# A change to a kernel

A Trainium2 kernel in raw Bass. Each change is traced through the code before it is run; then its result is given, and at the end why.

## The inputs

From the reference program:

~~~python
kernel_name = 'mk_hybrid_d2_jaxref_r8_0ae144'
~~~

The reference program's inputs, by name, type and shape:

~~~text
L0_attn_a_hidden_states: float32 [8, 256, 256]
L0_attn_a_Wq: float32 [2048, 256]
L0_attn_a_Wk: float32 [2048, 256]
L0_attn_a_Wv: float32 [2048, 256]
L0_attn_a_Wg: float32 [2048, 256]
L0_attn_a_Wo: float32 [256, 2048]
L0_attn_a_Ws1: float32 [16, 256]
L0_attn_a_Ws2: float32 [1024, 16]
L0_attn_a_bs2: float32 [1024]
L0_attn_a_g_norm_weight: float32 [128]
L0_attn_b_norm_w: float32 [256]
L0_attn_b_in_proj_w: float32 [3072, 256]
L0_attn_b_in_proj_b: float32 [3072]
L0_attn_b_conv_w: float32 [1536, 1, 4]
L0_attn_b_conv_b: float32 [1536]
L0_attn_b_x_proj_w: float32 [3096, 1536]
L0_attn_b_x_proj_b: float32 [3096]
L0_attn_b_A_log: float32 [24]
L0_attn_b_log2_alpha_base: float32 [24]
L0_attn_b_log2_beta: float32 [24]
L0_attn_b_surprise_ema: float32 [24]
L0_attn_b_out_proj_w: float32 [256, 1536]
L0_attn_b_out_proj_b: float32 [256]
L0_attn_b_res_gate: float32 [1]
L0_ffn_w_gate_up: float32 [2048, 256]
L0_ffn_w_proj: float32 [256, 1024]
L1_attn_a_qkv: float32 [256, 768]
L1_attn_a_o_proj: float32 [256, 256]
L1_attn_a_gamma: float32 [256]
L1_attn_a_beta: float32 [256]
L1_attn_b_w_q: float32 [256, 2048]
L1_attn_b_w_kv: float32 [256, 1024]
L1_attn_b_w_dense: float32 [2048, 256]
L1_ffn_gate_w: float32 [64, 256]
L1_ffn_w1: float32 [64, 176, 256]
L1_ffn_w2: float32 [64, 256, 176]
L1_ffn_w3: float32 [64, 176, 256]
L1_ffn_sw1: float32 [352, 256]
L1_ffn_sw2: float32 [256, 352]
L1_ffn_sw3: float32 [352, 256]
~~~

## The kernel

This version passes the check below. Parts that the changes do not touch are left out, as marked.

~~~python
from contextlib import ExitStack
import concourse.bass as bass
from concourse import mybir
F32 = mybir.dt.float32
BF16 = mybir.dt.bfloat16
F32R = mybir.dt.float32r
U32 = mybir.dt.uint32
I32 = mybir.dt.int32
ALU = mybir.AluOpType
ACT = mybir.ActivationFunctionType
AX = mybir.AxisListType
P = 128
BATCH, SEQ, D = 8, 256, 256
TILES = BATCH * SEQ // P
# ... lines 15 to 20 left out
class Steps:
    def __init__(self, engine, sem):
        self.engine, self.sem, self.base, self.n, self.first = engine, sem, 0, 0, 0
    def mark(self, instruction):
        instruction.then_inc(self.sem, 1)
        self.n += 1
        return self.n
    def wait(self, n):
        self.engine.wait_ge(self.sem, self.base + n)
    def done(self, instruction):
        self.wait(self.mark(instruction))
# ... lines 32 to 60 left out
        self.nc, self.layer, self.stack, self.sems = nc, layer, ExitStack(), []
# ... lines 62 to 68 left out
    def sb(self, name, shape, dt=F32):
        return self.stack.enter_context(self.nc.sbuf_tensor(f"{self.layer}_{name}", shape, dt))
    def ps(self, name, shape, dt=F32):
        return self.stack.enter_context(self.nc.psum_tensor(f"{self.layer}_{name}", shape, dt))
    def sem(self, name):
        self.sems.append(self.nc.alloc_semaphore(name=f"{self.layer}_{name}"))
        return self.sems[-1]
# ... lines 76 to 78 left out
        self.hidden, self.add, self.y_added = hidden, add, y_added
        self.rounds, self.tiles, self.chunks = rounds, tiles, chunks
# ... lines 81 to 84 left out
        self.ident = s.sb("ident", [P, P])
# ... lines 86 to 89 left out
def setup_block(nc, g, a, x_in, load=None):
    with Scope(nc, "setup") as s:
        loaded, made, own = s.sem("x_loaded"), s.sem("constants_made"), s.sem("pool_steps")
        with nc.Block() as block:
            @block.sync
            def _(sp):
                for h in range(4):
                    t = slice(h * TILES // 4, (h + 1) * TILES // 4)
                    sp.dma_start(g.x[:, t, :], x_in.rearrange("b (u p) d -> p (b u) d", p=P)[:, t, :]).then_inc(loaded, 16)
                sp.dma_start(g.ssm_norm_w[:], a["norm_wT"]).then_inc(loaded, 16)
                sp.dma_start(g.gamma[:], a["gammaT"]).then_inc(loaded, 16)
                sp.dma_start(g.beta[:], a["betaT"]).then_inc(loaded, 16)
                if load:
                    load(sp)
                sp.wait_ge(loaded, 7 * 16)
            @block.gpsimd
            def _(pool):
                st = Steps(pool, own)
                st.mark(nc.gpsimd.memset(g.ones[:], 1.0))
                st.mark(nc.gpsimd.memset(g.ident[:], 0.0))
                st.done(nc.gpsimd.memset(g.minus_half[:], -0.5))
                nc.gpsimd.affine_select(out=g.ident[:], in_=g.ident[:], compare_op=ALU.not_equal, fill=1.0,
                                        base=0, pattern=[[-1, P]], channel_multiplier=1).then_inc(made, 1)
                nc.gpsimd.affine_select(out=g.upper[:], in_=g.ones[:], compare_op=ALU.is_ge, fill=0.0,
                                        base=0, pattern=[[1, P]], channel_multiplier=-1).then_inc(made, 1)
                pool.wait_ge(made, 2)
NT = TILES // 2
# ... lines 117 to 122 stand in the diff
        xr = None if keep is not None else [s.sb(f"xr{i}", [P, D]) for i in range(ring)]
# ... lines 124 to 130 stand in the diff
            return keep[:, t, :] if keep is not None else xr[t % ring][:]
        with nc.Block() as block:
            @block.sync
            def _(sp):
                if load:
                    load(sp)
            @block.vector
            def _(dve):
                st = Steps(dve, dve_steps)
# ... lines 140 to 143 left out
                def variance(h):
# ... lines 145 to 156 left out
                    V.tensor_scalar(mean[:, c], mean[:, c], 0.5, None, ALU.mult).then_inc(var_ready, 1)
                def apply(h):
                    r = both if second is not None else rstd
                    dve.wait_ge(rstd_ready, h + 1)
                    for t in range(h * NT, (h + 1) * NT):
                        if keep is None:
                            wait(dve, turned, t - ring + 1)
                        V.tensor_scalar(normed(t), g.x[:, t, :], mean[:, t:t + 1], r[:, t:t + 1],
                                        ALU.subtract, ALU.mult).then_inc(xr_ready, 1)
                collect(0)
                variance(0)
                collect(1)
# ... lines 169 to 174 stand in the diff
                    make(pool)
                st = Steps(pool, pool_steps)
                G = nc.gpsimd
                half = g.minus_half[:, 0:NT]
                def scales(h):
                    c = slice(h * NT, (h + 1) * NT)
                    pool.wait_ge(var_ready, h + 1)
                    if second is None:
                        G.tensor_tensor(rstd[:, c], ve[:, c], half, ALU.pow).then_inc(rstd_ready, 1)
                        return
                    st.done(G.tensor_tensor(rstd[:, c], ve[:, c], half, ALU.pow))
                    st.done(G.tensor_tensor(ratio[:, c], rstd[:, c], rstd[:, c], ALU.mult))
                    st.done(G.tensor_tensor(ratio[:, c], ratio[:, c], shift[:, c], ALU.mult))
                    st.done(G.tensor_scalar(ratio[:, c], ratio[:, c], second, None, ALU.add))
                    st.done(G.tensor_tensor(rstd2[:, c], ratio[:, c], half, ALU.pow))
                    G.tensor_tensor(both[:, c], rstd[:, c], rstd2[:, c], ALU.mult).then_inc(rstd_ready, 1)
# ... lines 191 to 203 stand in the diff
                    pe.wait_ge(xr_ready, t + 1)
                    wait(pe, stored, (t - ring + 1) * KD)
                    for k in range(KD):
                        last = nc.tensor.transpose(ps[t % ring][:, k, :], normed(t)[:, k * P:(k + 1) * P], g.ident[:])
                    last.then_inc(turned, 1)
            @block.scalar
            def _(act):
                for t in range(TILES):
                    act.wait_ge(turned, t + 1)
                    if scale is None:
                        nc.scalar.activation(g.xT[:, :, t * P:(t + 1) * P], ps[t % ring][:], ACT.Copy).then_inc(stored, KD)
                        continue
                    for k in range(KD):
                        nc.scalar.activation(g.xT[:, k, t * P:(t + 1) * P], ps[t % ring][:, k, :], ACT.Identity,
                                             scale=scale[:, k:k + 1],
                                             bias=0.0 if bias is None else bias[:, k:k + 1]).then_inc(stored, 1)
                act.wait_ge(stored, TILES * KD)
def wait(engine, sem, value):
    if not (isinstance(value, int) and value <= 0):
        engine.wait_ge(sem, value)
# ... lines 224 to 228 left out
HA, DA, MA = 16, 128, 64
PAIRS = HA // 2
CLAMP = 32.0
PAIR_W = 2 * 4 * DA
def attn_a_layer(nc, g, a):
    with Scope(nc, "attn_a") as s:
        w = [s.sb(f"w_{n}", [P, 2, KD, PAIR_W], F32R) for n in ("high", "low")]
        wo = s.sb("w_out", [P, HA, D])
# ... lines 237 to 246 left out
        def load(sp):
            sp.dma_start(ws1[:], a["ws1T"].rearrange("(k p) n -> p k n", p=P)).then_inc(small, 16)
            sp.dma_start(ws2[:], a["ws2b"]).then_inc(small, 16)
            sp.dma_start(gw[:], a["L0_attn_a_g_norm_weight"].rearrange("(p a) -> p a", a=1)).then_inc(small, 16)
            sp.dma_start(cos[:].rearrange("p c t -> p (c t)"), a["rope_cos"]).then_inc(small, 16)
            sp.dma_start(sin[:].rearrange("p c t -> p (c t)"), a["rope_sin"]).then_inc(small, 16)
            sp.dma_start(wo[:], a["woT"].rearrange("(h p) n -> p h n", p=P)).then_inc(small, 16)
            sp.dma_start(w_first[:], a["w_qkvg"][:, 0:PAIR_W].rearrange("(k p) n -> p k n", p=P)).then_inc(big, 16)
# ... lines 255 to 260 left out
    ps = [s.ps(f"ps{i}", [P, 512]) for i in range(2)]
    masked, s1_ready, s1_kept, done = (s.sem(n) for n in ("masked", "s1_ready", "s1_kept", "scaled"))
    with nc.Block() as block:
        @block.gpsimd
        def _(pool):
            nc.gpsimd.memset(s1[:], 1.0).then_inc(masked, 1)
            for i in range(2):
                for j in range(3):
                    nc.gpsimd.tensor_copy(tri[:, i, j, :], (g.ones if j == 1 else g.upper)[:]).then_inc(masked, 1)
        @block.vector
        def _(dve):
            dve.wait_ge(masked, 7)
            nc.vector.tensor_scalar(stri[:], tri[:], DA ** -0.5, None, ALU.mult).then_inc(done, 1)
            dve.wait_ge(small, 96)
            nc.vector.tensor_scalar(wo[:], wo[:], gw[:], 0.5, ALU.mult, ALU.mult).then_inc(done, 1)
            dve.wait_ge(big, 16)
            nc.vector.tensor_copy(w[0][:, 0], w_first[:]).then_inc(done, 1)
            dve.wait_ge(done, 3)
            nc.vector.tensor_tensor(w[1][:, 0], w_first[:], w[0][:, 0], ALU.subtract).then_inc(done, 1)
            dve.wait_ge(done, 4)
        @block.tensor
        def _(pe):
            pe.wait_ge(small, 96)
            for c in range(4):
                if c >= 2:
                    pe.wait_ge(s1_kept, c - 1)
                for k in range(KD):
                    last = nc.tensor.matmul(ps[c % 2][0:16, :], ws1[:, k, :], g.xT[:, k, c * 512:(c + 1) * 512],
                                            start=(k == 0), stop=(k == KD - 1))
                last.then_inc(s1_ready, 1)
        @block.scalar
        def _(act):
            act.wait_ge(masked, 7)
            for c in range(4):
                act.wait_ge(s1_ready, c + 1)
                nc.scalar.activation(s1[0:16, c * 512:(c + 1) * 512], ps[c % 2][0:16, :], ACT.Copy).then_inc(s1_kept, 1)
            act.wait_ge(s1_kept, 4)
def attn_a_block(nc, g, a, s, w, wo, ws2, s1, cos, sin, tri, stri):
    two = range(2)
    def ring(name, n, shape, dt=F32):
# ... lines 301 to 307 left out
    turned, crossed = ring("rope_a", 2, [P, 2, SEQ]), ring("rope_b", 2, [P, 2, SEQ])
    qT, kT = ring("qT", 2, [P, 2, SEQ]), ring("kT", 2, [P, 2, SEQ])
    at, w2 = s.sb("at", [P, 2, 3, P]), s.sb("w2", [P, 2, 3, P])
    okz, ex, exz, qv = (s.sb(n, [P, TPB, 2, MA]) for n in ("okz", "ex", "exz", "qv"))
    qvT = ring("qvT", 2, [P, SEQ])
    og, on, sqo = (s.sb(n, [P, 2, TPB, DA]) for n in ("og", "on", "sqo"))
# ... lines 314 to 328 left out
        s.sem(n) for n in ("slots_out", "q_out", "k_out", "vg_out", "sc_out", "ok_out", "sums_out", "esT_out", "qvT_out",
                           "w2_out", "o_out", "ogT_out", "y_out"))
    clipped, q_roped, k_roped, gs_kept, sc_masked, nmax_ready, enz_ready, qv_ready, w2_masked, og_ready, y_added = (
        s.sem(n) for n in ("clipped", "q_roped", "k_roped", "gs_kept", "sc_masked", "nmax_ready", "enz_ready", "qv_ready",
                           "w2_masked", "og_ready", "y_added"))
    es_ready, vg_kept, esT_kept, ex_ready, qvT_kept, oss_ready, ogT_kept = (
        s.sem(n) for n in ("es_ready", "vg_kept", "esT_kept", "ex_ready", "qvT_kept", "oss_ready", "ogT_kept"))
    on_ready, eps_set, osse_ready, rstd_ready, dve_steps = (s.sem(n) for n in ("on_ready", "eps_set", "osse_ready", "rstd_ready", "dve_steps"))
# ... lines 337 to 342 left out
    with nc.Block() as block:
        @block.sync
        def _(sp):
            for c in range((PAIRS - 1) * CHUNKS):
                wait(sp, w_low, c - 1)
                at_ = PAIR_W + c * P
                sp.dma_start(stage[c % 2][:], a["w_qkvg"][:, at_:at_ + P].rearrange("(k p) n -> p k n", p=P)).then_inc(w_staged[c % 2], 16)
# ... lines 350 to 668 left out
        def _(pool):
            G = nc.gpsimd
            def split_w(c):
# ... lines 672 to 675 left out
                G.tensor_copy(high, stage[c % 2][:]).then_inc(w_high, 1)
                pool.wait_ge(w_high, c + 1)
                G.tensor_tensor(low, stage[c % 2][:], high, ALU.subtract).then_inc(w_low, 1)
            def step(n, front, mid, late, last_):
                if late:
                    r = n - 1
                    pool.wait_ge(oss_ready, r + 1)
                    G.tensor_tensor(osse[:], oss[:], eps_o[:], ALU.add).then_inc(osse_ready, 1)
                    pool.wait_ge(osse_ready, r + 1)
                    wait(pool, og_ready, r)
                    G.tensor_tensor(orstd[:], osse[:], minus_half, ALU.pow).then_inc(rstd_ready, 1)
                if front and n + 1 < (PAIRS - 1) * CHUNKS:
                    split_w(n + 1)
            G.memset(eps_o[:], EPS_LN).then_inc(eps_set, 1)
            pool.wait_ge(eps_set, 1)
# ... lines 691 to 713 stand in the diff
            return t[:].unsqueeze(2).to_broadcast([P, per, GROUP])
# ... lines 715 to 789 stand in the diff
    rounds = TOKENS // NT
    two = range(2)
    with Scope(nc, layer) as s:
# ... lines 793 to 801 left out
        (x_high, x_low, gateup_ready, tanh_ready, h_ready, high_ready, squared, low_ready, summed, ss_ready, ss_copied,
         inv_ready, y_ready, dve_steps) = (s.sem(n) for n in (
             "x_high_ready", "x_low_ready", "gateup_ready", "tanh_ready", "h_ready", "high_ready", "squared",
             "low_ready", "summed", "ss_ready", "ss_copied", "inv_ready", "y_ready", "dve_steps"))
        y_added = [s.sem(f"y_added{i}") for i in two]
        with nc.Block() as block:
# ... lines 808 to 815 stand in the diff
                        if j == 0:
                            pe.wait_ge(x_low, m + 1)
                        wait(pe, h_ready, m * CH + j - 1)
                        for bank, at in ((gate[j % 2], j * P), (up[j % 2], H_FF + j * P)):
                            for k in range(KD):
                                for part in (xh, xl):
                                    last = mm(bank[:], guT[:, k, at:at + P], part[:, k, ds(m * NT, NT)],
                                              start=(k == 0 and part is xh), stop=(k == KD - 1 and part is xl))
                        last.then_inc(gateup_ready, 1)
                    def sum_squares():
                        pe.wait_ge(summed, (n + 1) * (CH - 1))
# ... lines 827 to 847 left out
            def _(act):
                for c in range(rounds):
                    nc.scalar.activation(xh[:, :, c * NT:(c + 1) * NT], g.xT[:, :, c * NT:(c + 1) * NT], ACT.Copy).then_inc(x_high, 1)
                def round_(n, p, back, front):
# ... lines 852 to 854 left out
                    for j in range(CH + 1):
# ... lines 856 to 859 left out
                        if j >= 1:
# ... lines 861 to 863 left out
                            nc.scalar.activation(hh[q][:, j - 1, :], h[(j - 1) % 2][:], ACT.Copy).then_inc(high_ready, 1)
                            wait(act, summed, m * (CH - 1) + (max(j - 3, 1) if j >= 3 else 0))
# ... lines 866 to 868 left out
            def _(pool):
                def round_(n, p, back, front):
                    m, q = n + 1, 1 - p
                    for j in range(CH):
                        if front and j:
# ... lines 874 to 876 left out
                            else:
                                pool.wait_ge(summed, m * (CH - 1) + j - 1)
                            nc.gpsimd.tensor_tensor(acc[q][:], sq[0][:] if j == 1 else acc[q][:], sq[j % 2][:], ALU.add).then_inc(summed, 1)
                        if back and j == 3:
                            pool.wait_ge(ss_copied, n + 1)
                            for i in two:
# ... lines 883 to 888 stand in the diff
                V = nc.vector
                for c in range(rounds):
                    dve.wait_ge(x_high, c + 1)
                    V.tensor_tensor(xl[:, :, c * NT:(c + 1) * NT], g.xT[:, :, c * NT:(c + 1) * NT],
                                    xh[:, :, c * NT:(c + 1) * NT], ALU.subtract).then_inc(x_low, 1)
                def round_(n, p, back, front):
                    m, q = n + 1, 1 - p
                    for j in range(CH + 1):
                        if back and j == 3:
                            dve.wait_ge(ss_ready, n + 1)
                            wait(dve, inv_ready, n)
                            V.tensor_scalar(ssum[:], ss[:], 1.0 / H_FF, 4 * EPS_F32, ALU.mult, ALU.add).then_inc(ss_copied, 1)
# ... lines 901 to 914 left out
                        if front and j >= 1:
# ... lines 916 to 918 left out
                            V.tensor_tensor(hl[q][:, j - 1, :], h[(j - 1) % 2][:], hh[q][:, j - 1, :],
                                            ALU.subtract).then_inc(low_ready, 1)
# ... lines 921 to 923 left out
HM, DM, SM = 24, 64, 64
# ... lines 925 to 928 left out
HT, HTILES = HB * SEQ, HB * TPB
# ... lines 930 to 943 left out
def conv_block(nc, g, a, s, xm, half):
    two = range(2)
    PAD = 3
    NT = 512
# ... lines 948 to 956 left out
    ps = [[s.ps(f"ps{i}{t}", [P, NT]) for t in two] for i in two]
# ... lines 958 to 960 left out
    dve_steps = s.sem("dve_steps")
    with nc.Block() as block:
        @block.sync
        def _(sp):
            for c in range(CM):
                if c == 1:
                    sp.dma_start(bias[:], a["in_bxT"]).then_inc(small, 16)
                    sp.dma_start(cw[:], a["conv_wT"].rearrange("(c p) n -> p c n", p=P)).then_inc(small, 16)
                    sp.dma_start(cb[:], a["conv_bT"]).then_inc(small, 16)
                wait(sp, ps_out, 2 * (c - RW) + 2)
                sp.dma_start(w[c % RW][:].rearrange("p k n -> p (k n)"),
                             a["in_wx"][c].rearrange("p k n -> p (k n)")).then_inc(w_loaded[c % RW], 16)
        @block.tensor
        def _(pe):
            for c in range(CM):
                pe.wait_ge(w_loaded[c % RW], 16 * (c // RW + 1))
                for t in two:
                    wait(pe, ps_kept, 2 * (c - 2) + t + 1)
                    at = half * HT + t * NT
                    for k in range(KD):
                        last = nc.tensor.matmul(ps[c % 2][t][:], w[c % RW][:, k, :], g.xT[:, k, at:at + NT],
                                                start=(k == 0), stop=(k == KD - 1))
                    last.then_inc(ps_out, 1)
# ... lines 984 to 1014 left out
        def _(pool):
            for i in two:
                nc.gpsimd.memset(xp[i][:, :, 0:PAD], 0.0).then_inc(padded, 1)
# ... lines 1018 to 1052 left out
def surprise_block(nc, g, a, s, xm, surprise, ab):
    M2 = 2 * HM
    NT = 512
# ... lines 1056 to 1064 left out
    ps = [s.ps(f"ps{i}", [M2, NT]) for i in range(2)]
    T = s.ps("T", [P, 8, M2])
    loaded, out, kept, turned, turned_kept, e_ready, steps = (s.sem(n) for n in (
# ... lines 1068 to 1070 left out
    with nc.Block() as block:
        @block.sync
        def _(sp):
            sp.wait_ge(zeroed, 1)
            sp.dma_start(w[:, :, 0:HM], a["xw_dt"].rearrange("(c p) n -> p c n", p=P)).then_inc(loaded, 16)
            sp.dma_start(w[:, :, HM:M2], a["head_mean"].rearrange("(c p) n -> p c n", p=P)).then_inc(loaded, 16)
            sp.dma_start(b[0:HM, :], a["xb_dt"]).then_inc(loaded, 16)
            for i, n in enumerate(("A_log", "log2_alpha_base", "log2_beta", "surprise_ema")):
                sp.dma_start(hv[:, i, :], bcast(a[f"L0_attn_b_{n}"], HM)).then_inc(loaded, 16)
        @block.gpsimd
        def _(pool):
            nc.gpsimd.memset(b[:], 0.0).then_inc(zeroed, 1)
# ... lines 1083 to 1113 left out
        def _(dve):
# ... lines 1115 to 1131 left out
            dt, mean = dm[:, :, 0:HM], dm[:, :, HM:M2]
# ... lines 1133 to 1142 left out
def scan_block(nc, g, a, s, xm, surprise, ab, half):
    two = range(2)
# ... lines 1145 to 1149 left out
    ow = s.sb("w_out", [P, 2, D])
# ... lines 1151 to 1188 left out
    dve_steps, act_steps, pool_steps = s.sem("dve_steps"), s.sem("act_steps"), s.sem("pool_steps")
# ... lines 1190 to 1204 left out
    with nc.Block() as block:
        @block.sync
        def _(sp):
# ... lines 1208 to 1212 left out
            def load_pair(c):
                wait(sp, z_out, (c - 1) * HB + 1)
                wait(sp, o_out, (c - 1) * HB)
                at = ds(c % 2, 1)
# ... lines 1217 to 1232 left out
        def _(pool):
            G = nc.gpsimd
# ... lines 1235 to 1279 left out
        def _(pe):
            mm, tr = nc.tensor.matmul, nc.tensor.transpose
            pe.wait_ge(loaded, 5 * 16)
            def round_(n, p, tail, back, front, split):
# ... lines 1284 to 1357 left out
                def part(chunks):
# ... lines 1359 to 1490 left out
def small_attn_layer(nc, g, a):
    with Scope(nc, "small") as s:
# ... lines 1493 to 1495 left out
        loaded, made = s.sem("loaded"), s.sem("made")
        def load(sp):
            sp.dma_start(wqkv[:], a["L1_attn_a_qkv"].rearrange("(k p) n -> p k n", p=P)).then_inc(loaded, 16)
            sp.dma_start(wo[:], a["L1_attn_a_o_proj"].rearrange("(k p) n -> p k n", p=P)).then_inc(loaded, 16)
        def make(pool):
# ... lines 1501 to 1506 left out
def small_attn_block(nc, g, s, wqkv, wo, neg, loaded, made):
    two = range(2)
# ... lines 1509 to 1528 left out
    dve_steps, act_steps = s.sem("dve_steps"), s.sem("act_steps")
    rounds = BATCH // 2
    with nc.Block() as block:
        @block.gpsimd
        def _(pool):
            def round_(r):
                for u in two:
                    pool.wait_ge(v_out[u], r)
                    nc.gpsimd.tensor_copy(xc[u][:], g.xT[:, :, ds((r * 2 + u) * SEQ, SEQ)]).then_inc(x_copied[u], 1)
            round_(0)
            with pool.Fori(1, rounds) as r:
                round_(r)
# ... lines 1541 to 1624 left out
        def _(dve):
# ... lines 1626 to 1628 left out
            def round_(r):
                st.enter(r, 2 * 4 + 2 * 2)
                for u in two:
# ... lines 1632 to 1636 left out
                    V.tensor_reduce(nmax[u][:, 1:2], sm[u][:, 1:3, :], AX.XY, ALU.max, negate=True).then_inc(max_ready[u], 1)
# ... lines 1638 to 1649 left out
                round_(r)
            for u in two:
                dve.wait_ge(y_added[u], rounds)
NE, TOPK, CAP, HE = 64, 6, 128, 176
# ... lines 1654 to 1660 stand in the diff
        weights = ExpertWeights(nc, a, s)
        with Scope(nc, f"{layer}_first") as f:
            xn = f.sb("xn", [P, TILES, D + NE])
# ... lines 1664 to 1670 stand in the diff
    def __init__(self, nc, a, s):
        self.nc, self.a = nc, a
        self.w13 = [s.sb(f"w13_{i}", [P, KD, 2 * HE]) for i in range(WEIGHTS)]
        self.w2 = [s.sb(f"w2_{i}", [W2_ROWS, 2, D]) for i in range(WEIGHTS)]
        self.loaded = [s.sem(f"w_loaded{i}") for i in range(WEIGHTS)]
    def load(self, e):
        i = e % WEIGHTS
        self.nc.sync.dma_start(self.w13[i][:].rearrange("p k n -> p (k n)"), self.a["w13T"][e]).then_inc(self.loaded[i], 16)
        self.nc.sync.dma_start(self.w2[i][:].rearrange("p k n -> p (k n)"), self.a["w2T"][e]).then_inc(self.loaded[i], 16)
def route_block(nc, g, a, layer, xn, xn_rows, x_rows, idx, weights):
    U = TILES // 2
    two = range(2)
    with Scope(nc, layer) as s:
# ... lines 1684 to 1697 left out
        (loaded, pads, made, scores_ready, stored, logits_out, max_ready, exp_ready, mask_ready, mask_turned, val_ready,
         found_ready, moved, merged_ready, merged_turned, idx_ready) = (s.sem(n) for n in (
             "loaded", "pads", "made", "scores_ready", "stored", "logits_out", "max_ready", "exp_ready", "mask_ready",
             "mask_turned", "val_ready", "found_ready", "moved", "merged_ready", "merged_turned", "idx_ready"))
        dve_steps = s.sem("dve_steps")
        shared = shared_expert(nc, g, a, f"{layer}_shared", s)
        with nc.Block() as block:
# ... lines 1705 to 1721 left out
            def _(pool):
                G = nc.gpsimd
                G.memset(zrow[:], 0.0).then_inc(made, 1)
                for r in two:
                    pool.wait_ge(made, r + 1)
                    G.iota(order[r * NE:(r + 1) * NE, :], pattern=[[-1, U * P]], base=TOKENS - r * U * P, channel_multiplier=0,
                           allow_small_or_imprecise_dtypes=True).then_inc(made, 1)
                pool.wait_ge(made, 3)
                G.iota(slot[:], pattern=[[0, 1]], base=0, channel_multiplier=1,
                       allow_small_or_imprecise_dtypes=True).then_inc(made, 1)
# ... lines 1732 to 1853 left out
def shared_expert(nc, g, a, layer, s):
    NT = 512
# ... lines 1856 to 1865 left out
    loaded, silu_ready, gateup_ready, tanh_ready, h_ready, y_ready, y_added = (s.sem(f"shared_{n}") for n in (
        "loaded", "silu_ready", "gateup_ready", "tanh_ready", "h_ready", "y_ready", "y_added"))
# ... lines 1868 to 1870 left out
        for c, (at, m) in enumerate(parts):
            sp.dma_start(w2[0:m, c, :], a["sw2T"][at:at + m, :]).then_inc(loaded, 16)
    def gate_up(pe, c, j):
        at, size = parts[j]
# ... lines 1875 to 1886 left out
        for j, (at, size) in enumerate(parts):
# ... lines 1888 to 1890 left out
    def tanh(act, c, j):
        at, size = parts[j]
# ... lines 1893 to 1896 left out
    def hidden(dve, c, j):
        at, size = parts[j]
# ... lines 1899 to 1913 left out
def experts_block(nc, g, a, layer, xn_rows, idx, x_rows, weights):
    GATHERED, OUTS = 8, 4
    two = range(2)
    HH = HE // 2
    with Scope(nc, layer) as s:
# ... lines 1919 to 1926 left out
        X = [s.ps(f"X{u}", [P, KD, P]) for u in two]
        H = [s.ps(f"H{u}", [P, 2 * HE]) for u in two]
        W = [s.ps(f"W{u}", [P, 2, P]) for u in two]
        Yp = [s.ps(f"Y{u}", [P, D]) for u in two]
        gathered = [s.sem(f"gathered{i}") for i in range(GATHERED)]
        stored = [s.sem(f"stored{i}") for i in range(OUTS)]
        x_out, x_kept, h_out, th_ready, hh_ready, w_out, w_kept, y_out, y_kept, x_moved, dve_steps = (
            s.sem(n) for n in ("x_out", "x_kept", "h_out", "th_ready", "hh_ready", "w_out", "w_kept",
                               "y_out", "y_kept", "x_moved", "dve_steps"))
        with nc.Block() as block:
            @block.sync
            def _(sp):
                sp.dma_start(x_rows[0][0:TOKENS, :].rearrange("(t p) d -> p t d", p=P), g.x[:]).then_inc(x_moved, 16)
                for e in range(WEIGHTS, NE):
                    sp.wait_ge(y_out, e - WEIGHTS + 1)
                    weights.load(e)
                for i in range(OUTS):
                    sp.wait_ge(stored[i], 16 * (NE // OUTS))
# ... lines 1945 to 2007 left out
            def _(act):
# ... lines 2009 to 2017 left out
                def keep_h(e):
                    act.wait_ge(w_out, e + 1)
                    wait(act, y_out, e - 1)
                    F(hT[e % 2][:], W[e % 2][0:HH], ACT.Copy).then_inc(w_kept, 1)
# ... lines 2022 to 2031 left out
            def _(dve):
                st = Steps(dve, dve_steps)
                V = nc.vector
                def hidden(e):
# ... lines 2036 to 2038 left out
                    wait(dve, w_out, e - 1)
                    V.tensor_tensor(hh[e % 2][:], sg[e % 2][:], H[e % 2][:, HE:2 * HE], ALU.mult).then_inc(hh_ready, 1)
                def gated(e):
                    dve.wait_ge(y_out, e + 1)
                    wait(dve, stored[e % OUTS], 16 * (e // OUTS))
                    V.tensor_scalar(out[e % OUTS][:], Yp[e % 2][:], xe[e % GATHERED][:, D + e:D + e + 1], 0.5,
                                    ALU.mult, ALU.mult).then_inc(y_kept, 1)
                hidden(0)
                for e in range(NE + 1):
                    if e + 1 < NE:
# ... lines 2049 to 2059 stand in the diff
            def _(sp):
                for q in range(4):
# ... lines 2062 to 2075 stand in the diff
    with Scope(nc, "gqa") as s:
        wq = s.sb("w_q", [P, KD, NG, HPG * DG])
        wkv = s.sb("w_kv", [P, KD, 2, NG * DG])
        wd = s.sb("w_dense", [P, HG, D])
        neg = s.sb("causal", [P, P], BF16)
        idb = s.sb("ident_bf16", [P, P], BF16)
        loaded, made = s.sem("loaded"), s.sem("made")
        def load(sp):
            for k in range(KD):
                sp.dma_start(wq[:, k], a["L1_attn_b_w_q"][k * P:(k + 1) * P, :].rearrange("p (g n) -> p g n", g=NG)).then_inc(loaded, 16)
                for half in range(2):
                    sp.dma_start(wkv[:, k, half], a["L1_attn_b_w_kv"][k * P:(k + 1) * P, half * NG * DG:(half + 1) * NG * DG]
                                 ).then_inc(loaded, 16)
            sp.dma_start(wd[:], a["L1_attn_b_w_dense"].rearrange("(h p) n -> p h n", p=P)).then_inc(loaded, 16)
        def make(pool):
# ... lines 2091 to 2094 left out
            nc.gpsimd.tensor_copy(idb[:], g.ident[:]).then_inc(made, 1)
        norm_block(nc, g, "gqa", load=load, make=make)
        gqa_block(nc, g, s, wq, wkv, wd, neg, idb, loaded, made)
def gqa_block(nc, g, s, wq, wkv, wd, neg, idb, loaded, made):
    two, heads = range(2), range(HPG)
# ... lines 2100 to 2121 left out
    dve_steps, act_steps = s.sem("dve_steps"), s.sem("act_steps")
# ... lines 2123 to 2126 left out
    with nc.Block() as block:
        @block.tensor
        def _(pe):
# ... lines 2130 to 2132 left out
            def round_(n, back, front):
# ... lines 2134 to 2137 left out
                def project_q(j):
# ... lines 2139 to 2141 left out
                    for h in two:
                        at = (2 * j + h) * DG
# ... lines 2144 to 2185 left out
                def context(h):
                    pe.wait_ge(pT_kept[h], n + 1)
                    vb, at = v[(n // NG) % 2], n % NG
# ... lines 2189 to 2291 left out
        def _(dve):
# ... lines 2293 to 2299 left out
            def round_(n, back, front):
                if not back:
                    return
                def row_max(h):
                    dve.wait_ge(s_out[h], n + 1)
                    st.mark(V.tensor_reduce(nmax[h][:, 0:1], M[h][:, 0, :], AX.X, ALU.max, negate=True))
                    V.tensor_reduce(nmax[h][:, 1:2], M[h][:, 1:3, :], AX.XY, ALU.max, negate=True).then_inc(max_ready[h], 1)
# ... lines 2307 to 2329 left out
        def _(pool):
            for b in range(BATCH):
                x, to = g.xT[:, :, b * SEQ:(b + 1) * SEQ], xc[b % 2]
                wait(pool, k_out, (b - 1) * NG)
                nc.gpsimd.tensor_copy(to[0][:], x).then_inc(x_high, 1)
# ... lines 2335 to 2349 stand in the diff
        if "L0_attn_a" not in layers:
            setup_block(nc, g, a, a["L0_attn_a_hidden_states"])
        xn_rows = nc.dram_tensor("xn_rows", (TOKENS + CAP, D + NE), F32).ap()
        sums = [nc.dram_tensor(f"x_rows{i}", (TOKENS + CAP, D), F32).ap() for i in range(SUMS)]
        if "L0_attn_a" in layers:
            attn_a_layer(nc, g, a)
        whole = [(c * P, P) for c in range(H_FF // P)]
        gu_rows = nc.dram_tensor("ternary_gate_up", (P, KD * 2 * H_FF), F32).ap()
        wp_rows = nc.dram_tensor("ternary_proj", (P, H_FF // P * D), F32).ap()
        for layer in ("L0_ffn", "L0_attn_b", "L0_ffn2"):
            if layer not in layers:
                continue
            if layer == "L0_attn_b":
                ssm_layer(nc, g, a)
                continue
# ... lines 2365 to 2382 stand in the diff
            moe_layer(nc, g, a, "moe1", (xn_rows, sums))
# ... lines 2384 to 2397 stand in the diff
    out = {}
    def take(name):
        return a.pop(name)
    wq, wk = (take(f"L0_attn_a_{n}").reshape(PAIRS, 2, 2, DA // 2, D).transpose(0, 2, 1, 3, 4).reshape(PAIRS, 2 * DA, D)
              for n in ("Wq", "Wk"))
    wv, wg = (take(f"L0_attn_a_{n}").reshape(PAIRS, 2 * DA, D) for n in ("Wv", "Wg"))
    out["w_qkvg"] = np.concatenate([wq, wk, wv, wg], axis=1).reshape(HA * 4 * DA, D).T
# ... lines 2405 to 2407 left out
    pos = np.arange(SEQ, dtype=np.float32)
# ... lines 2409 to 2455 left out
~~~

## The check

Each version is built for the chip and then run in the instruction-level simulator with its race detector on. The run must end, and the outputs must be finite and agree with the reference within bounds. A version can fail by a data race, a semaphore race, a deadlock, NaN or inf, wrong values, a read of memory that it has not written, or a refusal by the build. The simulator fills memory that was never written with NaN and refuses most reads of bytes that still belong to an earlier tile.

## Change 1, to the kernel above

~~~diff
--- before.py
+++ after.py
@@ -117,6 +117,7 @@
 def norm_block(nc, g, layer, second=None, scale=None, bias=None, residual=False, keep=None, load=None, make=None):
     halves = range(2)
     ring = 4
+    POOL_TILES = 6
     with Scope(nc, f"{layer}_norm") as s:
         stats = s.sb("stats", [P, TILES, 6])
         work = s.sb("work", [P, 9, TILES])
@@ -124,7 +125,8 @@
         ps = [s.ps(f"ps{i}", [P, KD, P]) for i in range(ring)]
         stats_ready, dve_steps = s.sem("stats_ready"), s.sem("dve_steps")
         var_ready, rstd_ready, pool_steps = s.sem("var_ready"), s.sem("rstd_ready"), s.sem("pool_steps")
-        xr_ready, turned, stored, added = (s.sem(n) for n in ("xr_ready", "turned", "stored", "added"))
+        xr_ready, turned, stored, kept_ready, added, added_late = (
+            s.sem(n) for n in ("xr_ready", "turned", "stored", "kept_ready", "added", "added_late"))
         mean, ve, rstd, ratio, rstd2, both, shift = (work[:, i, :] for i in range(7))
         tmp, tmp2 = work[:, 7, :], work[:, 8, :]
         def normed(t):
@@ -169,6 +171,13 @@
                 variance(1)
                 apply(0)
                 apply(1)
+                if residual:
+                    dve.wait_ge(kept_ready, 2)
+                    for t in range(POOL_TILES, TILES):
+                        dve.wait_ge(xr_ready, t + 1)
+                        V.tensor_scalar(g.x[:, t, :], g.x[:, t, :], ratio[:, t:t + 1], shift[:, t:t + 1],
+                                        ALU.mult, ALU.subtract).then_inc(added_late, 1)
+                    dve.wait_ge(added_late, TILES - POOL_TILES)
             @block.gpsimd
             def _(pool):
                 if make:
@@ -191,13 +200,14 @@
                 for h in halves:
                     scales(h)
                 if residual:
-                    st.mark(G.tensor_tensor(shift, mean, rstd, ALU.mult))
-                    st.done(G.tensor_scalar(ratio, rstd, 1.0, None, ALU.add))
-                    for t in range(TILES):
+                    G.tensor_tensor(shift, mean, rstd, ALU.mult).then_inc(kept_ready, 1)
+                    G.tensor_scalar(ratio, rstd, 1.0, None, ALU.add).then_inc(kept_ready, 1)
+                    pool.wait_ge(kept_ready, 2)
+                    for t in range(POOL_TILES):
                         pool.wait_ge(xr_ready, t + 1)
                         G.tensor_scalar(g.x[:, t, :], g.x[:, t, :], ratio[:, t:t + 1], shift[:, t:t + 1],
                                         ALU.mult, ALU.subtract).then_inc(added, 1)
-                    pool.wait_ge(added, TILES)
+                    pool.wait_ge(added, POOL_TILES)
             @block.tensor
             def _(pe):
                 for t in range(TILES):
@@ -691,23 +701,29 @@
             run(step)
 H_FF = 4 * D
 GROUP = 64
-def ternary_block(nc, g, layer, w_in, groups, rows, wT):
-    width = w_in.shape[1]
-    W = rows * width
+def ternary_block(nc, g, layer, w_gate_up, w_proj, guT, wpT):
+    rows = H_FF // (2 * P)
+    W = rows * D
+    assert W == H_FF
     per = W // GROUP
-    KW = width // P
+    whole = [(w_gate_up[i * rows * P:(i + 1) * rows * P, :].rearrange("(u p) n -> p u n", p=P), rows,
+              guT[:, :, i * rows * P:(i + 1) * rows * P].rearrange("p k (u n) -> p u k n", u=rows)) for i in range(2 * H_FF // (rows * P))]
+    whole += [(w_proj[i * P:(i + 1) * P, :].rearrange("(u p) n -> p u n", p=P), 1,
+               wpT[:, :, i * P:(i + 1) * P].rearrange("p k (u n) -> p u k n", u=1)) for i in range(D // P)]
+    groups = len(whole)
     two = range(2)
     with Scope(nc, layer) as s:
-        w32, wb, pos, sign, hat = ([s.sb(f"{n}{i}", [P, W], dt) for i in two] for n, dt in (
-            ("w32_", F32), ("wb", BF16), ("magnitude", F32), ("sign", F32), ("hat", F32)))
+        w32 = [s.sb(f"w32_{i}", [P, W]) for i in range(3)]
+        wb, pos, sign, hat = ([s.sb(f"{n}{i}", [P, W], dt) for i in two] for n, dt in (
+            ("wb", BF16), ("magnitude", F32), ("sign", F32), ("hat", F32)))
         mag, scl32, thr = ([s.sb(f"{n}{i}", [P, per]) for i in two] for n in ("mag", "scl32_", "thr"))
         scl = [s.sb(f"scl{i}", [P, per], BF16) for i in two]
         diff, wq = ([s.sb(f"{n}{i}", [P, W], BF16) for i in two] for n in ("diff", "wq"))
         w_out = [s.sb(f"w_out{i}", [P, W]) for i in two]
         ps = [s.ps(f"ps{i}", [P, W]) for i in two]
-        loaded, cast, abs_ready, hat_ready, signed, quantised, out_ready, turned, stored = ([s.sem(f"{n}{i}") for i in two] for n in (
-            "loaded", "cast", "abs_ready", "hat_ready", "signed", "quantised", "out_ready", "turned", "stored"))
-        steps = s.sem("dve_steps")
+        loaded = [s.sem(f"loaded{i}") for i in range(3)]
+        cast, abs_ready, sign_ready, hat_ready, quantised, out_ready, turned, stored, steps = (s.sem(n) for n in (
+            "cast", "abs_ready", "sign_ready", "hat_ready", "quantised", "out_ready", "turned", "stored", "dve_steps"))
         def grouped(t):
             return t[:].rearrange("p (a c) -> p a c", c=GROUP)
         def spread(t):
@@ -715,75 +731,64 @@
         with nc.Block() as block:
             @block.sync
             def _(sp):
-                for r in range(groups):
-                    i = r % 2
-                    wait(sp, cast[i], r // 2)
-                    sp.dma_start(w32[i][:].rearrange("p (u n) -> p u n", u=rows),
-                                 w_in[r * rows * P:(r + 1) * rows * P, :].rearrange("(u p) n -> p u n", p=P)).then_inc(loaded[i], 16)
+                for r, (source, u, _) in enumerate(whole):
+                    wait(sp, cast, r - 2)
+                    sp.dma_start(w32[r % 3][:].rearrange("p (u n) -> p u n", u=u), source).then_inc(loaded[r % 3], 16)
             @block.scalar
             def _(act):
                 F = nc.scalar.activation
-                for r in range(groups + 1):
-                    i, c = r % 2, r // 2
-                    if r < groups:
-                        act.wait_ge(cast[i], c + 1)
-                        wait(act, hat_ready[i], c)
-                        F(pos[i][:], wb[i][:], ACT.Abs).then_inc(abs_ready[i], 1)
-                        wait(act, signed[i], c)
-                        F(sign[i][:], wb[i][:], ACT.Sign).then_inc(abs_ready[i], 1)
+                def keep(r):
+                    _, u, to = whole[r]
+                    act.wait_ge(turned, r + 1)
+                    F(to, ps[r % 2][:].rearrange("p (u k n) -> p u k n", u=u, n=P), ACT.Copy).then_inc(stored, 1)
+                def start(r):
+                    i = r % 2
+                    act.wait_ge(loaded[r % 3], (r // 3 + 1) * 16)
+                    wait(act, quantised, r - 1)
+                    F(wb[i][:], w32[r % 3][:], ACT.Copy).then_inc(cast, 1)
+                    act.wait_ge(cast, r + 1)
+                    wait(act, hat_ready, r - 1)
+                    F(pos[i][:], wb[i][:], ACT.Abs).then_inc(abs_ready, 1)
+                    F(sign[i][:], wb[i][:], ACT.Sign).then_inc(sign_ready, 1)
+                start(0)
+                for r in range(groups):
+                    if r + 1 < groups:
+                        start(r + 1)
+                    act.wait_ge(quantised, r + 1)
+                    wait(act, turned, r - 1)
+                    F(w_out[r % 2][:], wq[r % 2][:], ACT.Copy).then_inc(out_ready, 1)
                     if r >= 1:
-                        j, c = (r - 1) % 2, (r - 1) // 2
-                        act.wait_ge(quantised[j], c + 1)
-                        wait(act, turned[j], c)
-                        F(w_out[j][:], wq[j][:], ACT.Copy).then_inc(out_ready[j], 1)
-                        act.wait_ge(turned[j], c + 1)
-                        F(wT[:, :, (r - 1) * rows * P:r * rows * P].rearrange("p k (u n) -> p u k n", u=rows),
-                          ps[j][:].rearrange("p (u k n) -> p u k n", u=rows, k=KW), ACT.Copy).then_inc(stored[j], 1)
-                for i in two:
-                    wait(act, stored[i], (groups + 1 - i) // 2)
-            @block.gpsimd
-            def _(pool):
-                for r in range(groups):
-                    i, c = r % 2, r // 2
-                    pool.wait_ge(hat_ready[i], c + 1)
-                    pool.wait_ge(abs_ready[i], 2 * c + 2)
-                    nc.gpsimd.tensor_tensor(hat[i][:], hat[i][:], sign[i][:], ALU.mult).then_inc(signed[i], 1)
+                        keep(r - 1)
+                keep(groups - 1)
+                act.wait_ge(stored, groups)
             @block.vector
             def _(dve):
                 st = Steps(dve, steps)
                 V = nc.vector
-                for r in range(groups + 1):
-                    i, c = r % 2, r // 2
-                    if r < groups:
-                        dve.wait_ge(loaded[i], (c + 1) * 16)
-                        wait(dve, quantised[i], c)
-                        wait(dve, abs_ready[i], 2 * c)
-                        V.tensor_copy(wb[i][:], w32[i][:]).then_inc(cast[i], 1)
-                    if r >= 1:
-                        j, d = (r - 1) % 2, (r - 1) // 2
-                        dve.wait_ge(signed[j], d + 1)
-                        st.done(V.tensor_tensor(diff[j][:], hat[j][:], wb[j][:], ALU.subtract))
-                        wait(dve, out_ready[j], d)
-                        V.tensor_tensor(wq[j][:], wb[j][:], diff[j][:], ALU.add).then_inc(quantised[j], 1)
-                    if r < groups:
-                        dve.wait_ge(abs_ready[i], 2 * c + 1)
-                        st.done(V.tensor_reduce(mag[i][:], grouped(pos[i]), AX.X, ALU.add))
-                        st.done(V.tensor_scalar(scl[i][:], mag[i][:], 1.0 / GROUP, 1e-8, ALU.mult, ALU.max))
-                        st.mark(V.tensor_scalar(scl32[i][:], scl[i][:], 1.0, None, ALU.mult))
-                        st.done(V.tensor_scalar(thr[i][:], scl[i][:], 0.5 + 2.0 ** -9, None, ALU.mult))
-                        wait(dve, signed[i], c)
-                        st.done(V.tensor_tensor(grouped(hat[i]), grouped(pos[i]), spread(thr[i]), ALU.is_gt))
-                        V.tensor_tensor(grouped(hat[i]), grouped(hat[i]), spread(scl32[i]), ALU.mult).then_inc(hat_ready[i], 1)
+                for r in range(groups):
+                    i = r % 2
+                    dve.wait_ge(abs_ready, r + 1)
+                    st.done(V.tensor_reduce(mag[i][:], grouped(pos[i]), AX.X, ALU.add))
+                    st.done(V.tensor_scalar(scl[i][:], mag[i][:], 1.0 / GROUP, 1e-8, ALU.mult, ALU.max))
+                    st.mark(V.tensor_scalar(scl32[i][:], scl[i][:], 1.0, None, ALU.mult))
+                    st.done(V.tensor_scalar(thr[i][:], scl[i][:], 0.5 + 2.0 ** -9, None, ALU.mult))
+                    st.done(V.tensor_tensor(grouped(hat[i]), grouped(pos[i]), spread(thr[i]), ALU.is_gt))
+                    st.done(V.tensor_tensor(grouped(hat[i]), grouped(hat[i]), spread(scl32[i]), ALU.mult))
+                    dve.wait_ge(sign_ready, r + 1)
+                    V.tensor_tensor(hat[i][:], hat[i][:], sign[i][:], ALU.mult).then_inc(hat_ready, 1)
+                    dve.wait_ge(hat_ready, r + 1)
+                    st.done(V.tensor_tensor(diff[i][:], hat[i][:], wb[i][:], ALU.subtract))
+                    wait(dve, out_ready, r - 1)
+                    V.tensor_tensor(wq[i][:], wb[i][:], diff[i][:], ALU.add).then_inc(quantised, 1)
             @block.tensor
             def _(pe):
                 for r in range(groups):
-                    i, c = r % 2, r // 2
-                    pe.wait_ge(out_ready[i], c + 1)
-                    wait(pe, stored[i], c)
+                    pe.wait_ge(out_ready, r + 1)
+                    wait(pe, stored, r - 1)
                     for k in range(W // P):
-                        last = nc.tensor.transpose(ps[i][:, k * P:(k + 1) * P], w_out[i][:, k * P:(k + 1) * P], g.ident[:])
-                    last.then_inc(turned[i], 1)
-def ternary_ffn_block(nc, g, layer, guT, wpT, reloaded=None):
+                        last = nc.tensor.transpose(ps[r % 2][:, k * P:(k + 1) * P], w_out[r % 2][:, k * P:(k + 1) * P], g.ident[:])
+                    last.then_inc(turned, 1)
+def ternary_ffn_block(nc, g, layer, guT, wpT, moved, again):
     NT = 512
     CH = H_FF // P
     NU = NT // P
@@ -808,8 +813,8 @@
             @block.tensor
             def _(pe):
                 mm = nc.tensor.matmul
-                if reloaded is not None:
-                    pe.wait_ge(reloaded, 32)
+                if again:
+                    pe.wait_ge(moved, 32)
                 def round_(n, p, back, front):
                     m, q = n + 1, 1 - p
                     def gate_up(j):
@@ -883,6 +888,7 @@
                                 wait(pool, y_added[i], n * 2)
                             nc.gpsimd.tensor_tensor(inv[:], ssum[:], g.minus_half[:, 0:NU], ALU.pow).then_inc(inv_ready, 1)
                 pipelined(pool, rounds, round_)
+                pool.wait_ge(moved, 32)
             @block.vector
             def _(dve):
                 st = Steps(dve, dve_steps)
@@ -1654,7 +1660,7 @@
 HS = 2 * HE
 TOKENS = BATCH * SEQ
 SUMS = 2
-def moe_layer(nc, g, a, layer, dram):
+def moe_layer(nc, g, a, layer, dram, out=None):
     xn_rows, x_rows = dram
     with Scope(nc, layer) as s:
         idx = s.sb("token_of_slot", [P, NE], U32)
@@ -1664,7 +1670,7 @@
             norm_block(nc, g, layer, keep=xn[:, :, 0:D])
             route_block(nc, g, a, f"{layer}_route", xn, xn_rows, x_rows, idx, weights)
         experts_block(nc, g, a, f"{layer}_exp", xn_rows, idx, x_rows, weights)
-        sum_block(nc, g, f"{layer}_sum", x_rows)
+        sum_block(nc, g, f"{layer}_sum", x_rows, out)
 WEIGHTS = 16
 W2_ROWS = 96
 class ExpertWeights:
@@ -2049,11 +2055,11 @@
                         hidden(e + 1)
                     if e >= 1:
                         gated(e - 1)
-def sum_block(nc, g, layer, x_rows):
+def sum_block(nc, g, layer, x_rows, out=None):
     QT = TILES // 4
     with Scope(nc, layer) as s:
         part = [s.sb(f"part{i}", [P, TILES, D]) for i in range(SUMS - 1)]
-        loaded, steps = s.sem("loaded"), s.sem("dve_steps")
+        summed, stored = s.sem("summed"), s.sem("stored")
         loaded = [s.sem(f"loaded{q}") for q in range(4)]
         with nc.Block() as block:
             @block.sync
@@ -2062,14 +2068,21 @@
                     for to, rows in zip([g.x] + part, x_rows):
                         sp.dma_start(to[:, q * QT:(q + 1) * QT, :],
                                      rows[q * QT * P:(q + 1) * QT * P, :].rearrange("(t p) d -> p t d", p=P)).then_inc(loaded[q], 16)
+                if out is not None:
+                    tiles = out.rearrange("b (u p) d -> p (b u) d", p=P)
+                    for q in range(4):
+                        sp.wait_ge(summed, (q + 1) * (SUMS - 1))
+                        sp.dma_start(tiles[:, q * QT:(q + 1) * QT, :], g.x[:, q * QT:(q + 1) * QT, :]).then_inc(stored, 16)
+                    sp.wait_ge(stored, 16 * 4)
+                sp.wait_ge(summed, 4 * (SUMS - 1))
             @block.vector
             def _(dve):
-                st = Steps(dve, steps)
                 for q in range(4):
                     dve.wait_ge(loaded[q], 16 * SUMS)
                     for i in range(SUMS - 1):
+                        wait(dve, summed, q * (SUMS - 1) + i if i else 0)
                         at = slice(q * QT, (q + 1) * QT)
-                        st.done(nc.vector.tensor_tensor(g.x[:, at, :], g.x[:, at, :], part[i][:, at, :], ALU.add))
+                        nc.vector.tensor_tensor(g.x[:, at, :], g.x[:, at, :], part[i][:, at, :], ALU.add).then_inc(summed, 1)
 HG, NG, DG = 16, 4, 128
 HPG = HG // NG
 def gqa_layer(nc, g, a):
@@ -2335,15 +2348,6 @@
                 pool.wait_ge(x_high, b + 1)
                 nc.gpsimd.tensor_tensor(to[1][:], x, to[0][:], ALU.subtract).then_inc(x_split, 1)
 LAYERS = ("L0_attn_a", "L0_ffn", "L0_attn_b", "L0_ffn2", "L1_attn_a", "L1_ffn", "L1_attn_b", "L1_ffn2")
-def keep_block(nc, layer, tiles, rows):
-    with Scope(nc, layer) as s:
-        moved = s.sem("moved")
-        with nc.Block() as block:
-            @block.sync
-            def _(sp):
-                for t, r in zip(tiles, rows):
-                    sp.dma_start(r, t[:].rearrange("p a c -> p (a c)").bitcast(F32)).then_inc(moved, 16)
-                sp.wait_ge(moved, 32)
 def build(nc, a, out, layers=LAYERS):
     with Scope(nc, "all") as s:
         g = Shared(s)
@@ -2365,18 +2369,18 @@
             with Scope(nc, f"{layer}_weights") as f:
                 guT = f.sb("guT", [P, KD, 2 * H_FF], F32R)
                 wpT = f.sb("wpT", [P, H_FF // P, D], F32R)
-                reloaded, load = f.sem("reloaded"), None
-                if layer == "L0_ffn2" and "L0_ffn" in layers:
-                    def load(pool):
-                        for t, r in zip((guT, wpT), (gu_rows, wp_rows)):
-                            pool.dma_start(t[:].rearrange("p a c -> p (a c)"), r).then_inc(reloaded, 16)
-                else:
-                    ternary_block(nc, g, f"{layer}_quant_gu", a["L0_ffn_w_gate_up"], 4, H_FF // (2 * P), guT)
-                    ternary_block(nc, g, f"{layer}_quant_p", a["L0_ffn_w_proj"], D // P, 1, wpT)
-                    if layer == "L0_ffn":
-                        keep_block(nc, f"{layer}_keep", (guT, wpT), (gu_rows, wp_rows))
-                norm_block(nc, g, layer, make=load)
-                ternary_ffn_block(nc, g, layer, guT, wpT, reloaded if load else None)
+                moved = f.sem("weights_moved")
+                again = layer == "L0_ffn2" and "L0_ffn" in layers
+                def reload(pool):
+                    for t, r in zip((guT, wpT), (gu_rows, wp_rows)):
+                        pool.dma_start(t[:].rearrange("p a c -> p (a c)"), r).then_inc(moved, 16)
+                def keep(pool):
+                    for t, r in zip((guT, wpT), (gu_rows, wp_rows)):
+                        pool.dma_start(r, t[:].rearrange("p a c -> p (a c)")).then_inc(moved, 16)
+                if not again:
+                    ternary_block(nc, g, f"{layer}_quant", a["L0_ffn_w_gate_up"], a["L0_ffn_w_proj"], guT, wpT)
+                norm_block(nc, g, layer, make=reload if again else keep)
+                ternary_ffn_block(nc, g, layer, guT, wpT, moved, again)
         if "L1_attn_a" in layers:
             small_attn_layer(nc, g, a)
         if "L1_ffn" in layers:
@@ -2384,14 +2388,7 @@
         if "L1_attn_b" in layers:
             gqa_layer(nc, g, a)
         if "L1_ffn2" in layers:
-            moe_layer(nc, g, a, "moe2", (xn_rows, sums))
-        with Scope(nc, "end") as e:
-            stored = e.sem("stored")
-            with nc.Block() as block:
-                @block.sync
-                def _(sp):
-                    sp.dma_start(out.rearrange("b (u p) d -> p (b u) d", p=P), g.x[:]).then_inc(stored, 16)
-                    sp.wait_ge(stored, 16)
+            moe_layer(nc, g, a, "moe2", (xn_rows, sums), out)
 def lay_out(inputs):
     import numpy as np
     a = {k: np.asarray(v) for k, v in inputs.items()}
~~~

### Trace

1. The diff, in order.
- `norm_block`: adds `POOL_TILES = 6` and semaphores `kept_ready`, `added_late`. The residual update of `g.x` goes to Pool for tiles 0..5 and to Vector for tiles 6..15.
- `ternary_block`: one call covers both weights, with a list `whole`, three `w32` buffers, single semaphores instead of pairs, the cast on Scalar and the sign product on Vector.
- `ternary_ffn_block`: `reloaded` becomes `moved, again`; Pool waits `moved` at its end.
- `moe_layer`, `sum_block`: an `out` argument, semaphores `summed`, `stored`, and output stores per quarter.
- `keep_block` and the "end" block go. The weight save moves to the Pool queue inside `norm_block` through `make=keep`.

2. Norm, Pool side. `shift = mean*rstd` and `ratio = rstd+1` each increment `kept_ready`; `pool.wait_ge(kept_ready, 2)` is the total, so it needs both. Was anything still reading the old `shift` or `ratio`? With `second` set, the readers are `st.done` operations up to `rstd2`, and the final `both` reads `rstd` and `rstd2` only. With `second` None, `scales` touches neither. The read of `rstd` after `scales(1)` has the same place and operands as before; each core handles its own 16 partitions in both instructions, so the cross-core hazard of Pool instructions does not arise.

3. Norm, Vector side. After `apply(1)`, `dve.wait_ge(kept_ready, 2)` orders the scalar reads behind Pool. For t=6 it waits `xr_ready` 7, its own increment from the apply of tile 6, so the in-place write follows that read of `g.x`. For t=15 it waits 16. Pool writes t=0..5 after `xr_ready` 1..6. The tiles are disjoint. `added_late` reaches 10 = 16-6, `added` reaches 6. Can it deadlock? Pool reaches `kept_ready` after `var_ready` 2, which Vector gives before `apply(0)`, and applies depend on Tensor and Scalar alone. No cycle. Both pointer scalars are F32.

4. Ternary shapes. `rows` = 1024/256 = 4, W = 4*256 = 1024 = `H_FF`, per = 16. Gate-up: 2048/512 = 4 entries, source [128,4,256], target `guT[:, :, 512i:512i+512]` as [128,4,2,128]. Projection: 2 entries, source [128,1,1024], target [128,1,8,128]. `groups` = 6. `ps` with u=4, n=128 gives k=2; with u=1, k=8. Both match their targets. The tuple of nine names meets nine strings; four buffer lists meet four pairs.

5. Loads. r=0,1,2 go at once. r=3 into `w32[0]` waits `cast` 1, the completion of the Copy that read round 0. r=5 into `w32[2]` waits `cast` 3, the reader of round 2. Scalar waits `loaded[r % 3]` at (r//3+1)*16: r=4 needs 32 on `loaded[1]`. Could two loads in flight share one semaphore? Load r is issued after cast r-3, which waited for the full earlier count, so no.

6. Scalar `start(r)`. `wb[i]` for r=2 waits `quantised` 1, the last Vector reader of `wb[0]`; that reader lies after `abs_ready` 1 and `sign_ready` 1, so the old Abs and Sign reads are done too. `cast` r+1 is waited before Abs and Sign read `wb`. `pos[i]` and `sign[i]` are free at `hat_ready` r-1, since the last reader of `sign` increments it and the `pos` reader completed before.

7. Vector round r. `abs_ready` r+1 precedes the reduce; `st.done` separates reduce, scale, threshold, comparison and product, and the `scl32` mark is covered by the following done. `sign_ready` r+1 precedes `hat*sign`; `hat_ready` r+1 precedes `diff`. The old explicit wait on `quantised` by Vector is gone: is `diff[i]` overwritten while the round r-2 add reads it? `abs_ready` r+1 comes after Scalar saw `quantised` r-1, so the add is complete. `wq[i]` waits `out_ready` r-1, the Copy of round r-2.

8. Scalar main loop and Tensor. r=0: start(1), `quantised` 1, copy to `w_out[0]`. r=1: start(2) needs `quantised` 1, then `quantised` 2, copy, `keep(0)` on `turned` 1. r=2: start(3) needs 2; copy to `w_out[0]` waits `turned` 1, its reader. r=5: no start, `quantised` 6, `turned` 4, copy, `keep(4)`, then `keep(5)` with `turned` 6, and `stored` 6. Tensor round 2 waits `stored` 1 before rewriting `ps[0]`; round 5 waits 4. Each `ps` is 4 KiB, two banks, so the pair never shares a bank. Vector round r needs `abs_ready` r+1 from the preceding Scalar iteration and `out_ready` r-1 from earlier, hence no cycle.

9. Values. The sign product moves engine, with the same operands. The bf16 cast moves from Vector to Scalar Copy; both compute in FP32 and write BF16. Whether rounding differs is not something the Trainium skill details, but ordinary nearest rounding gives equal bits. Space grows by 4 KiB, while the block's buffers (about 56 KiB) with `g.x`, `g.xT`, `guT`, `wpT` (56 KiB) stay far from 208 KiB.

10. Save of weights. `keep` copies an F32R source to an F32 row without `bitcast`. Per the Trainium skill's DMA page a float32r source is read as float32, and casts belong to the gpsimd queue anyway; this is that queue. The source was complete at `act.wait_ge(stored, groups)` before the block ended. During norm and FFN, `guT` and `wpT` are only read. `pool.wait_ge(moved, 32)` covers both DMAs before the weight scope ends, and thus before `L0_ffn2` reloads the DRAM rows. On reload Tensor also waits 32 before its first matmul. `moved` belongs to scope `f`, which outlives both blocks.

11. `sum_block`. SUMS-1 = 1, so `q * (SUMS - 1) + i if i else 0` evaluates to 0 and the wait is skipped; that matters only for later parts. Vector waits `loaded[q]` 32 and increments `summed`. The store of quarter q waits `summed` q+1, so it reads finished bytes; other quarters are disjoint. `stored` is waited at 64, the total of four. With no `out`, `summed` 4 replaces the removed `st.done`. The view `p (b u) d` with a tile slice is the form that `setup_block` uses. Only moe2 passes `out`, and it runs last in `LAYERS`, so the removed final store is replaced in full.

12. Weighing. No fault was found. The riskiest new access is the weight save, covered by `pool.wait_ge(moved, 32)`; next is the reuse of `diff`, closed by Scalar's `wait(act, quantised, r - 1)` ahead of `abs_ready`. The forecast is a pass, with a small remainder for hidden scope lines and cast rounding.

Verdict before the run: it passes the check (chance of passing: 88 in 100).

### Result

The version passed the check. It also gave the right result on a Trainium2 chip.

## Why change 1 passed

A near version failed with a semaphore race:

~~~text
SemaphoreRace: Pool (I-15373) waits for semaphore $109 ssm_norm_added >= 6, which can be met by Pool (I-15246) (incremented it to 1), Pool (I-15248) (incremented it to 2), Pool (I-15250) (incremented it to 3), Pool (I-15252) (incremented it to 4), Pool (I-15254) (incremented it to 5), Pool (I-15256) (incremented it to 6) and also by DVE (I-15196) (incremented it to 7), DVE (I-15198) (incremented it to 8), DVE (I-15200) (incremented it to 9), DVE (I-15202) (incremented it to 10), DVE (I-15204) (incremented it to 11), DVE (I-15206) (incremented it to 12), DVE (I-15208) (incremented it to 13), DVE (I-15210) (incremented it to 14), DVE (I-15212) (incremented it to 15), DVE (I-15214) (incremented [cut]
~~~

From that version to this one:

~~~diff
--- before.py
+++ after.py
@@ -126,5 +126,6 @@
         stats_ready, dve_steps = s.sem("stats_ready"), s.sem("dve_steps")
         var_ready, rstd_ready, pool_steps = s.sem("var_ready"), s.sem("rstd_ready"), s.sem("pool_steps")
-        xr_ready, turned, stored, kept_ready, added = (s.sem(n) for n in ("xr_ready", "turned", "stored", "kept_ready", "added"))
+        xr_ready, turned, stored, kept_ready, added, added_late = (
+            s.sem(n) for n in ("xr_ready", "turned", "stored", "kept_ready", "added", "added_late"))
         mean, ve, rstd, ratio, rstd2, both, shift = (work[:, i, :] for i in range(7))
         tmp, tmp2 = work[:, 7, :], work[:, 8, :]
@@ -176,6 +177,6 @@
                         dve.wait_ge(xr_ready, t + 1)
                         V.tensor_scalar(g.x[:, t, :], g.x[:, t, :], ratio[:, t:t + 1], shift[:, t:t + 1],
-                                        ALU.mult, ALU.subtract).then_inc(added, 1)
-                    dve.wait_ge(added, TILES)
+                                        ALU.mult, ALU.subtract).then_inc(added_late, 1)
+                    dve.wait_ge(added_late, TILES - POOL_TILES)
             @block.gpsimd
             def _(pool):
~~~

The easiest place to break is the split residual update in `norm_block`: two engines now rewrite `g.x`, Pool for 6 tiles and Vector for 16 - 6 = 10, and each counts its own completions.

The near version counted both on `added`. Its message says that Pool (I-15373) waits for `ssm_norm_added >= 6`, which Pool's six increments (I-15246 to I-15256) can meet, but DVE's (I-15196, I-15198 and on) also can. Vector may finish some late tiles before Pool finishes its six, so the value 6 did not prove that Pool's tiles were done. The rule, taken from the message, is that no set of increments that lacks one of those the wait counts may be able to meet it.

In this version Vector's update ends in `.then_inc(added_late, 1)` and Vector waits `dve.wait_ge(added_late, TILES - POOL_TILES)`, which is 10. Only Pool's six updates are left on `added`, so a wait for 6 there needs every one of them, and a wait for 10 needs every one of Vector's. The near version's `dve.wait_ge(added, TILES)` asked for the full 16 and is not the wait that the message names; the ambiguity was in Pool's partial count.

The simulator run passed, and the separate chip run gave the right result.

The trace in hindsight. The forecast was right. Step 3 decided it: it recounts `added` to 6 and `added_late` to 10 and shows the tiles disjoint, but does not state that each semaphore has one incrementing engine, the property the near version lacked. Step 12 ranked the weight save as the main risk instead.

Step 3 is false where it says "applies depend on Tensor and Scalar alone": `apply` also has `dve.wait_ge(rstd_ready, h + 1)`, which Pool increments. No cycle follows, since Pool's `scales` waits only for `var_ready` and its own steps, and Vector gives `var_ready` 2 before `apply(0)`.

Step 9's open doubt, the rounding of the bf16 cast moved to Scalar, rested on a guess; the check and the chip run show that the results stay within the bounds for these inputs, not that the bits are equal.

To carry over. When a loop is split between two engines and each waits for its own share, check for every partial-count wait that each increment of its semaphore that it does not count is ordered after the wait or after the increments that it counts.
